# A change to a kernel

A Trainium2 kernel in raw Bass. Each change is traced through the code before it is run; then its result is given, and at the end why.

## The inputs

From the reference program:

~~~python
kernel_name = 'mk_flamingo_gated_d2_seqx_r4_d2bd43'
~~~

The reference program's inputs, by name, type and shape:

~~~text
x: float32 [128, 128, 256]
ctx_1024: float32 [128, 128, 256]
mask_BxSxS2_ik1: int32 [128, 128, 128]
g_xattn: float32 [2]
g_ffn: float32 [2]
L0_ffn_kernel: bfloat16 [256, 256]
L0_ffn_input_scale: float32 [1]
L0_ffn_kernel_scale: float32 [1]
L0_ffn_bias: bfloat16 [256]
L1_xattn_Wq: float32 [256, 256]
L1_xattn_bq: float32 [256]
L1_xattn_Wk: float32 [256, 256]
L1_xattn_bk: float32 [256]
L1_xattn_Wv: float32 [256, 256]
L1_xattn_bv: float32 [256]
L1_xattn_Wo: float32 [256, 256]
L1_xattn_bo: float32 [256]
L1_ffn_weight: float32 [256, 256]
L1_ffn_gamma: float32 [256]
L1_ffn_beta: float32 [256]
~~~

## The kernel

This version passes the check below. Parts that the changes do not touch are left out, as marked.

~~~python
from contextlib import ExitStack
import concourse.bass as bass
from concourse import mybir
FP32 = mybir.dt.float32
BF16 = mybir.dt.bfloat16
I32 = mybir.dt.int32
U32 = mybir.dt.uint32
ALU = mybir.AluOpType
ACT = mybir.ActivationFunctionType
AX = mybir.AxisListType
P = 128
D = 256
H = 16
# ... lines 14 to 16 left out
DC = D // P
# ... lines 18 to 20 left out
RING = 4
UNROLL = 2 * RING
EPS = 1e-5
SCALE = float(DH) ** -0.5
# ... lines 25 to 34 left out
def build(nc, x, ctx, mask, g_xattn, g_ffn, f8_kernel, in_scale, kernel_scale, f8_bias,
          wq, bq, wk, bk, wv, bv, wo, bo, w_tern, gamma, beta, out):
    NB = x.shape[0]
    x_d = x.rearrange("b s d -> s b d")
# ... lines 39 to 44 left out
    with stack:
        def sb(name, shape, dt):
            return stack.enter_context(nc.sbuf_tensor(name, shape, dt))
        def ps(name, shape, dt):
            return stack.enter_context(nc.psum_tensor(name, shape, dt))
        def sem(name):
            return stack.enter_context(nc.semaphore(name))
        X = sb("X", [P, NB * D], FP32)
        identf = sb("identf", [P, P], FP32)
        ident = sb("ident", [P, P], BF16)
        gate = sb("gate", [P, 4], FP32)
        scales = sb("scales", [P, 4], FP32)
        inv_sk = sb("inv_sk", [P, 1], FP32)
        f8_bias_bc = sb("f8_bias_bc", [P, D], BF16)
        f8_w = sb("f8_w", [P, DC, D], BF16)
# ... lines 60 to 68 left out
        eps_col = sb("eps_col", [P, 2], FP32)
        zeros = sb("zeros", [P, D], BF16)
        stat4 = sb("stat4", [P, NB, 2], FP32)
        rstd4 = sb("rstd4", [P, NB], FP32)
        absmax = sb("absmax", [P, NB], FP32)
        QK = [sb(f"QK{n}", [P, G, 2, HG * DH], FP32) for n in range(RING)]
        parts = [sb(f"parts{n}", [P, G * 2 * HG, BLK, DH], BF16) for n in range(2)]
        stk = [sb(f"stk{n}", [P, 2, H, P], BF16) for n in range(2)]
        rest = sb("rest", [P, 2 * D], FP32)
        V = [sb(f"V{n}", [P, H, VW], FP32) for n in range(RING)]
# ... lines 79 to 82 left out
        a_probs = [stk[0][:, n, :, :].rearrange("p h t -> p (h t)").bitcast(FP32)
                   .rearrange("p (h t) -> p h t", h=H // 2) for n in range(2)]
        spare = stk[1][:, :, :, :].rearrange("p w h t -> p (w h t)").bitcast(FP32)
        a_t, a_e = spare[:, 0:2 * D], spare[:, 2 * D:4 * D]
        a_ctx = [spare[:, (4 + n) * D:(5 + n) * D] for n in range(RING)]
        a_xn = [rest[:, n * D:(n + 1) * D] for n in range(2)]
# ... lines 89 to 95 stand in the diff
        stat = [sb(f"stat{n}", [P, 2], FP32) for n in range(RING)]
        rstd = [sb(f"rstd{n}", [P, 2], FP32) for n in range(RING)]
        stat_f = [sb(f"stat_f{n}", [P, 2], FP32) for n in range(2)]
        rstd_f = [sb(f"rstd_f{n}", [P, 2], FP32) for n in range(2)]
        nmax = sb("nmax", [P, H], FP32)
        shift = sb("shift", [P, 2 * H], BF16)
        shift_T = sb("shift_T", [2 * H, P], BF16)
        rden = sb("rden", [P, H], FP32)
        attn = sb("attn", [P, D], FP32)
# ... lines 105 to 111 stand in the diff
        ff_qT = ff_qT2[:, 0:DC, :]
        heads_eo = sb("heads_eo", [P, 2], FP32)
        a_stat = sb("a_stat", [P, 2, 4, 2], FP32)
        a_rstd = sb("a_rstd", [P, 2, 4], FP32)
# ... lines 116 to 121 stand in the diff
        attn_nT = in_T[:, 0:DC, :]
        c_x = [stk[0][:, :, :, :].rearrange("p w h t -> p (w h t)").bitcast(FP32)[:, n * 2 * D:(n + 1) * 2 * D]
               for n in range(RING)]
        c_f = [stk[1][:, 0, n * 8:(n + 1) * 8, :].rearrange("p h t -> p (h t)").bitcast(FP32)
# ... lines 126 to 131 left out
        mask_b = [f8_w[:, n // 2, n % 2 * P:(n % 2 + 1) * P] for n in range(RING)]
        mask_T = [f8_bias_bc[:, n * P:(n + 1) * P] for n in range(2)]
# ... lines 134 to 140 left out
        bank_m = ps("bank_m", [P, 512], FP32)
        bank_tb = [b[:, :].bitcast(BF16) for b in bank_t]
# ... lines 143 to 159 left out
        pool_own = sem("pool_own")
        vec_own = sem("vec_own")
        x_in = [sem(f"x_in{n}") for n in range(UNROLL)]
        ctx_in = [sem(f"ctx_in{n}") for n in range(RING)]
        mask_in = [sem(f"mask_in{n}") for n in range(2)]
        stats_made = sem("stats_made")
        rstd_made = sem("rstd_made")
        xn_made = sem("xn_made")
# ... lines 168 to 171 left out
        v_made = sem("v_made")
# ... lines 173 to 176 left out
        max_read = sem("max_read")
        shift_made = sem("shift_made")
        shift_Td = sem("shift_Td")
        shift_out = sem("shift_out")
        shift_in = sem("shift_in")
        scores = sem("scores")
        probs_made = sem("probs_made")
        attn_made = sem("attn_made")
        attn_out = sem("attn_out")
        attn_back = sem("attn_back")
        attn_read = sem("attn_read")
        fstats_made = sem("fstats_made")
# ... lines 189 to 194 stand in the diff
        attn_x = sem("attn_x")
        x_added = sem("x_added")
        fq_made = sem("fq_made")
        fq_T = sem("fq_T")
        fq_out = sem("fq_out")
        fy_made = sem("fy_made")
# ... lines 201 to 230 left out
        def part(n, b, which=None):
# ... lines 232 to 238 left out
        def steps(run, lo, hi, first, last, engine, close=lambda: None):
# ... lines 240 to 244 left out
            with engine.Fori(first, last - UNROLL + 1, UNROLL) as i:
                for k in range(UNROLL):
# ... lines 247 to 250 left out
        def steps_a(run, engine, close=lambda: None):
            def outside(i):
                run(i, i % UNROLL, lambda off: 0 <= i + off < NB)
                close()
            for i in range(A_LO, A_FIRST):
                outside(i)
            with engine.Fori(A_FIRST, A_LAST - UNROLL + 1, UNROLL) as i:
                for k in range(UNROLL):
                    run(i + k, (A_FIRST + k) % UNROLL, lambda off: True)
# ... lines 260 to 266 stand in the diff
                return X[:, b * D:(b + 1) * D]
            return X[:, bass.ds(b * D, D)]
        def xs2(b):
            if isinstance(b, int):
                return X[:, b * D:(b + 2) * D]
            return X[:, bass.ds(b * D, 2 * D)]
        def at(t, b):
            return t[:, b, :] if isinstance(b, int) else t[:, bass.ds(b, 1), :].rearrange("p o n -> p (o n)")
# ... lines 275 to 281 left out
        def steps_c(run, lo, hi, first, last, engine, close=lambda: None):
            def outside(i):
                run(i, i % RING, lambda off: 0 <= i + off < NB // 2)
# ... lines 285 to 297 left out
        def _(sp):
            for tile, src in ((gate[:, 0:2], rows(g_xattn)), (gate[:, 2:4], rows(g_ffn)),
                              (scales[:, 0:1], rows(in_scale)), (scales[:, 1:2], rows(kernel_scale)),
                              (f8_bias_bc[:, :], rows(f8_bias)),
                              (f8_w[:, :, :], f8_kernel.rearrange("(c p) n -> p c n", p=P)),
# ... lines 303 to 307 left out
                sp.dma_start(tile, src).then_inc(consts_in, 16)
            for n, w in enumerate((wq, wk, wv, wo, w_tern)):
                sp.dma_start(X[:, (NB - 10 + 2 * n) * D:(NB - 8 + 2 * n) * D].rearrange("p (c n) -> p c n", c=DC),
                             w.rearrange("(c p) n -> p c n", p=P)).then_inc(weights_in, 16)
            def step_a(i, k, live):
                if live(3):
                    if live(-1):
                        sp.wait_ge(slot_used, 1)
# ... lines 316 to 323 stand in the diff
            with sp.Fori(A_FIRST, A_LAST - UNROLL + 1, UNROLL) as i:
                for k in range(UNROLL):
                    step_a(i + k, (A_FIRST + k) % UNROLL, lambda off: True)
            for i in range(A_LAST, A_HI):
                step_a(i, i % UNROLL, lambda off, i=i: 0 <= i + off < NB)
            sp.drain().then_inc(pass_ends[0], 1)
            sp.wait_ge(pass_ends[0], 5)
            def step_b(i, k, live):
                if live(4):
                    if live(2):
                        sp.wait_ge(ctx_used, 1)
                        sp.sem_inc(ctx_used, -1)
                    s = k % 2
                    sp.dma_start(ctx_t[s], at(ctx_d, i + 4)).then_inc(ctx_in[s], 16)
                    if live(2):
                        sp.wait_ge(mask_used, 1)
                        sp.sem_inc(mask_used, -1)
                    sp.dma_start(mask_t[k % 2], at(mask_d, i + 4)).then_inc(mask_in[k % 2], 16)
                if live(0):
                    sp.wait_ge(shift_out, 1)
                    sp.sem_inc(shift_out, -1)
                    sp.dma_start(stk[k % 2][SHIFT_ROW:SHIFT_ROW + 2, 0, :, :], shift_T[:, :]).then_inc(shift_in, 16)
            steps(step_b, B_LO, B_HI, B_FIRST, B_LAST, sp)
            sp.drain().then_inc(pass_ends[1], 1)
            sp.wait_ge(pass_ends[1], 5)
            def step_c(i, k):
                sp.wait_ge(x_done, 1)
                sp.sem_inc(x_done, -1)
                sp.dma_start(at2(out_d, 2 * i), at2(x_view, 2 * i)).then_inc(stored[k], 16)
            with sp.Fori(0, NB // 2 - RING + 1, RING) as i:
                for k in range(RING):
                    step_c(i + k, k)
            for k in range(RING):
                sp.wait_ge(stored[k], 16 * (NB // 2 // RING))
        @block.gpsimd
        def _(pool):
            own = [0]
            def mine(ins):
                own[0] += 1
                ins.then_inc(pool_own, 1)
# ... lines 364 to 370 stand in the diff
            mine(nc.gpsimd.memset(ident[:, :], 0.0))
            mine(nc.gpsimd.memset(identf[:, :], 0.0))
            settle()
            for m in (ident, identf):
                nc.gpsimd.affine_select(out=m[:, :], in_=m[:, :], compare_op=ALU.not_equal, fill=1.0, base=0,
                                        pattern=[[-1, P]], channel_multiplier=1).then_inc(ident_made, 1)
            mine(nc.gpsimd.memset(eps_col[:, 0:1], EPS))
            mine(nc.gpsimd.memset(eps_col[:, 1:2], -0.5))
            mine(nc.gpsimd.memset(zeros[:, :], 0.0))
            mine(nc.gpsimd.memset(zero_col[:, :], 0.0))
            mine(nc.gpsimd.memset(sh, 0.0))
# ... lines 382 to 385 left out
            def inverse_root(dst, tmp, var):
                mine(nc.gpsimd.tensor_tensor(tmp, var, eps_col[:, 0:1], ALU.add))
                settle()
                return nc.gpsimd.tensor_tensor(dst, tmp, eps_col[:, 1:2], ALU.pow)
            def split_parts(k2, k4):
                pool.wait_ge(high_made, 1)
                pool.sem_inc(high_made, -1)
                nc.gpsimd.tensor_tensor(rest[:, :].rearrange("p (h d) -> p h d", d=DH),
                                        QK[k4][:, :, :, :].rearrange("p g w (h d) -> p (g w h) d", d=DH),
                                        part(k2, 0), ALU.subtract).then_inc(rest_made, 1)
            def split_low(k2):
                pool.wait_ge(mid_made, 1)
                pool.sem_inc(mid_made, -1)
                nc.gpsimd.tensor_tensor(part(k2, 2), rest[:, :].rearrange("p (h d) -> p h d", d=DH),
# ... lines 400 to 412 stand in the diff
                    pool.sem_inc(in_out, -1)
# ... lines 414 to 419 stand in the diff
                        mine(v_ins)
                        settle()
                        pool.sem_inc(v_made, 1)
# ... lines 423 to 447 stand in the diff
            pool.wait_ge(pass_ends[0], 5)
            def step_b(i, k, live):
                if live(-3):
                    pool.wait_ge(fstats_made, 1)
# ... lines 452 to 454 left out
                if live(3):
                    pool.wait_ge(stats_made, 1)
                    pool.sem_inc(stats_made, -1)
                    s = (k + 3) % RING
                    inverse_root(rstd[s][:, 0:1], rstd[s][:, 1:2], stat[s][:, 1:2]).then_inc(rstd_made, 1)
                if live(-4):
                    pool.wait_ge(last_normed, 1)
                    pool.sem_inc(last_normed, -1)
                    mine(nc.gpsimd.tensor_tensor(ff_t[:, :], ff_t[:, :], gamma_bc[:, :], ALU.mult))
                    settle()
                    nc.gpsimd.tensor_tensor(ff_t[:, :], ff_t[:, :], beta_bc[:, :], ALU.add).then_inc(last_scaled, 1)
# ... lines 466 to 473 left out
            pool.drain().then_inc(pass_ends[1], 1)
            pool.wait_ge(pass_ends[1], 5)
            def step_c(k):
                pool.wait_ge(fq_out, 1)
                pool.sem_inc(fq_out, -1)
                nc.gpsimd.tensor_scalar(c_qT[k % 2].rearrange("p c b t -> p (c b t)"),
                                        c_f[k % 2].rearrange("p c b t -> p (c b t)"), ROUND, ROUND,
                                        ALU.add, ALU.subtract).then_inc(fq_made, 1)
# ... lines 482 to 485 left out
        def _(act):
            act.wait_ge(consts_in, 16 * 16)
            nc.scalar.activation(gate[:, :], gate[:, :], ACT.Tanh).then_inc(gates_made, 1)
# ... lines 489 to 495 left out
            def copy_stack(k2, g, bank=None):
                act.wait_ge(stack_T, g + 1)
                bank = g % 2 if bank is None else bank
                nc.scalar.activation(stk[k2][:, :, g * HG:(g + 1) * HG, :].rearrange("p w h t -> p w (h t)"),
                                     bank_tb[bank].rearrange("p (w n) -> p w n", w=2), ACT.Copy).then_inc(stack_out, 1)
            def exp_group(g):
                act.wait_ge(scores, g + 1)
                nc.scalar.activation(probs[g % 2][:, :, :], bank_exp[g % 2][:, :, :], ACT.Exp,
                                     scale=SCALE).then_inc(probs_made, 1)
            def copy_shift():
                act.wait_ge(shift_Td, 1)
                act.sem_inc(shift_Td, -1)
                nc.scalar.activation(shift_T[:, :], bank_xb[0][0:2 * H, 0:P], ACT.Copy).then_inc(shift_out, 1)
            def copy_attn():
                act.wait_ge(attn_made, 1)
                act.sem_inc(attn_made, -1)
                nc.scalar.activation(attn_T[:, :, :].rearrange("p g t -> p (g t)"), bank_o[:, :], ACT.Copy)\
                  .then_inc(attn_out, 1)
            def high(k2, k4):
                nc.scalar.activation(part(k2, 0), QK[k4][:, :, :, :].rearrange("p g w (h d) -> p (g w h) d", d=DH),
                                     ACT.Copy).then_inc(high_made, 1)
            def mid(k2):
                act.wait_ge(rest_made, 1)
                act.sem_inc(rest_made, -1)
                nc.scalar.activation(part(k2, 1), rest[:, :].rearrange("p (h d) -> p h d", d=DH), ACT.Copy)\
                  .then_inc(mid_made, 1)
            def exp_pair_of(n):
                act.wait_ge(scores, 1)
                act.sem_inc(scores, -1)
                nc.scalar.activation(a_probs[n], exp_pair[:, :, :, :].rearrange("p i h t -> p (i h) t"), ACT.Exp,
                                     scale=SCALE).then_inc(probs_made, 1)
            def normed(dst, b, s, n):
                return nc.scalar.activation(dst, xs(b), ACT.Identity, bias=a_shift[:, s, n:n + 1],
# ... lines 529 to 567 stand in the diff
            act.wait_ge(pass_ends[0], 5)
            def step_b(i, k, live):
                if live(2):
                    act.wait_ge(in_Td, 1)
                    act.sem_inc(in_Td, -1)
                    nc.scalar.activation(in_T[:, :, :].rearrange("p c t -> p (c t)"), bank_t[1][:, :], ACT.Copy)\
# ... lines 574 to 588 left out
                if live(-2):
                    act.wait_ge(cn_T, 1)
                    act.sem_inc(cn_T, -1)
                    nc.scalar.activation(attn_nT.rearrange("p c t -> p (c t)"), bank_m[:, 0:D],
                                         ACT.Copy).then_inc(cn_out, 1)
# ... lines 594 to 597 left out
                if live(0):
# ... lines 599 to 601 left out
                    nc.scalar.activation(mask_T[k % 2], bank_xb[1][:, 0:P], ACT.Copy).then_inc(mask_out, 1)
# ... lines 603 to 610 left out
            act.drain().then_inc(pass_ends[1], 1)
            act.wait_ge(pass_ends[1], 5)
            def step_c(i, k, live):
                if live(2):
                    nc.scalar.activation(c_x[(k + 2) % RING][:, 0:D], xs(2 * i + 4), ACT.Identity,
                                         bias=col(c_shift, 2 * i + 4), scale=col(rstd4, 2 * i + 4))                      .then_inc(c_centred, 1)
                if live(0):
                    act.wait_ge(fq_T, 1)
                    act.sem_inc(fq_T, -1)
                    for c in range(DC):
                        last = nc.scalar.activation(c_f[k % 2][:, c, :, :],
                                                    bank_t[k % 2][:, :].rearrange("p (b c t) -> p c b t", b=2, c=DC)[:, c],
                                                    ACT.Identity, bias=gb_T[:, 1, c:c + 1], scale=gb_T[:, 0, c:c + 1])
                    last.then_inc(fq_out, 1)
            steps_c(step_c, -2, NB // 2, C_FIRST, C_LAST, act)
        @block.vector
        def _(vec):
            own = [0]
            def mine(ins):
                own[0] += 1
                ins.then_inc(vec_own, 1)
                return own[0]
# ... lines 633 to 639 stand in the diff
            v = nc.vector
            mine(v.memset(ones, 1.0))
            mine(v.memset(a_stat[:, :, :, :], 1.0))
            mine(v.memset(bank_o[:, :], 0.0))
            vec.wait_ge(consts_in, 16 * 16)
            mine(v.reciprocal(scales[:, 2:3], scales[:, 0:1]))
            mine(v.reciprocal(inv_sk[:, :], scales[:, 1:2]))
            mine(v.tensor_tensor(scales[:, 3:4], scales[:, 0:1], scales[:, 1:2], ALU.mult))
            settle()
            mine(v.tensor_scalar(scales[:, 3:4], scales[:, 3:4], 1.0 / (F8_UP * F8_DOWN), None, ALU.mult))
# ... lines 650 to 680 left out
            v.reduce_sum(nmax[:, 0:1], absw, AX.X).then_inc(tern_sum, 1)
# ... lines 682 to 695 left out
            v.tensor_tensor(wt, above, below, ALU.subtract).then_inc(tern_sum, 1)
# ... lines 697 to 705 left out
            v.tensor_tensor(alpha[:, :], alpha[:, :], gate[:, 3:4], ALU.mult).then_inc(setup_done, 1)
            hand_back()
            def normed(dst, b, mean, rs):
                return v.tensor_scalar(dst, xs(b), mean, rs, ALU.subtract, ALU.mult)
# ... lines 710 to 721 left out
            def max_group(g):
                vec.wait_ge(max_scores, g + 1)
                last = v.tensor_reduce(nmax[:, g * HG:(g + 1) * HG], bank_max[g % 2][:, :, :], axis=AX.X,
                                       op=ALU.max, negate=True)
                if g < G - 2:
                    last.then_inc(max_read, 1)
                else:
                    mine(last)
            def shift_high():
                vec.sem_inc(max_scores, -G)
                settle()
                return mine(v.tensor_copy(shift[:, 0:H], nmax[:, :]))
            def shift_low(n_hi):
                settle(n_hi)
                v.tensor_tensor(shift[:, H:2 * H], nmax[:, :], shift[:, 0:H], ALU.subtract).then_inc(shift_made, 1)
            bank_oh = bank_o[:, :].rearrange("p (h c) -> p h c", h=H)
            def attn_normed():
                return v.tensor_tensor(attn[:, :].rearrange("p (h d) -> p h d", d=DH), bank_oh[:, :, 0:DH],
# ... lines 740 to 801 stand in the diff
                                         ALU.mult))
                    settle()
                    mine(v.tensor_scalar(a_e.bitcast(U32), a_t.bitcast(U32), EXPONENT, None, ALU.bitwise_and))
                    settle()
                    v.tensor_scalar(a_e, a_e, F8_LEAST, F8_ROUND, ALU.max, ALU.mult).then_inc(grid_made, 1)
            steps_a(step_a, vec, hand_back)
            vec.drain().then_inc(pass_ends[0], 1)
# ... lines 809 to 816 left out
            def step_b(i, k, live):
# ... lines 818 to 835 left out
                if live(-3):
                    settle(n_bnf)
                    v.bn_aggr(stat_f[nxt][:, :], st6f[:, :]).then_inc(fstats_made, 1)
# ... lines 839 to 842 left out
                if live(3):
                    n_bn = mine(v.bn_stats(st6[:, :], xs(i + 3)))
                if live(-2):
                    settle(n_rden)
                    attn_normed().then_inc(cn_made, 1)
                if live(3):
                    settle(n_bn)
                    v.bn_aggr(stat[s3][:, :], st6[:, :]).then_inc(stats_made, 1)
                if live(-4):
# ... lines 852 to 857 left out
                    normed(ff_t[:, :], i - 4, stat_f[here][:, 0:1], rstd_f[here][:, 0:1]).then_inc(last_normed, 1)
# ... lines 859 to 881 left out
                if live(0):
                    max_group(3)
                    n_hi = shift_high()
                if live(2):
                    vec.wait_ge(v_proj, 1)
                    vec.sem_inc(v_proj, -1)
                    v.tensor_tensor(V[s2][:, :, 0:DH], bank_t[1][:, 0:D].rearrange("p (h d) -> p h d", d=DH),
                                    bv_bc[:, :].rearrange("p (h d) -> p h d", d=DH), ALU.add).then_inc(qkv_read, 1)
# ... lines 890 to 894 left out
                if live(3):
                    vec.wait_ge(rstd_made, 1)
                    vec.sem_inc(rstd_made, -1)
                    normed(xn, i + 3, stat[s3][:, 0:1], rstd[s3][:, 0:1]).then_inc(xn_made, 1)
# ... lines 899 to 903 left out
                if live(1):
                    vec.wait_ge(last_T, 1)
                    vec.sem_inc(last_T, -1)
                    v.tensor_copy(stk[nxt][:, :, (G - 1) * HG:, :].rearrange("p w h t -> p w (h t)"),
                                  bank_tb[1].rearrange("p (w n) -> p w n", w=2)).then_inc(last_out, 1)
# ... lines 909 to 916 left out
            v.tensor_reduce(nmax[:, 0:1], absmax[:, :], axis=AX.X, op=ALU.max).then_inc(scale_in, 1)
# ... lines 918 to 928 left out
            vec.drain().then_inc(pass_ends[1], 1)
            vec.wait_ge(pass_ends[1], 5)
            def c_step(i, k, live):
                if live(-1):
                    vec.wait_ge(fy_made, 1)
                    vec.sem_inc(fy_made, -1)
                    v.scalar_tensor_tensor(xs_pair(2 * i - 2), bank_y[(k + 3) % RING],
                                           nmax[:, 4:5], xs_pair(2 * i - 2), ALU.mult, ALU.add).then_inc(x_done, 1)
                if live(2):
                    v.tensor_scalar(c_x[(k + 2) % RING][:, D:2 * D], xs(2 * i + 5), col(rstd4, 2 * i + 5),
                                    col(c_shift, 2 * i + 5), ALU.mult, ALU.add).then_inc(c_centred_v, 1)
            steps_c(c_step, -2, NB // 2 + 1, C_FIRST, C_LAST, vec)
        @block.tensor
        def _(pe):
            pe.wait_ge(ident_made, 2)
            pe.wait_ge(weights_in, 16 * 5)
            mm = nc.tensor.matmul
# ... lines 946 to 958 left out
            mm(bank_m[:, 0:1], ones, nmax[:, 0:1], start=True, stop=True).then_inc(tern_tot, 1)
            pe.wait_ge(tern_sum, 2)
            mm(bank_m[:, 1:3], ones, nmax[:, 3:5], start=True, stop=True).then_inc(tern_tot, 1)
# ... lines 962 to 964 left out
            def max_group(k2, g, masked=None):
                if g >= 2:
                    pe.wait_ge(max_read, g - 1)
# ... lines 968 to 976 left out
            def exp_group(k2, g, masked=None):
                if g >= 2:
                    pe.wait_ge(probs_made, g - 1)
# ... lines 980 to 988 left out
            def weigh_group(k4, g):
                pe.wait_ge(probs_made, g + 1)
# ... lines 991 to 994 left out
                if g == G - 1:
                    last.then_inc(attn_made, 1)
            def stack_group(k2, g, bank, copied, signal=stack_T):
                if copied:
                    pe.wait_ge(stack_out, copied)
                for w in range(2):
                    for j in range(HG):
                        n = w * HG + j
                        last = nc.tensor.transpose(
                            bank_tb[bank][:, n * P:(n + 1) * P],
                            parts[k2][:, (g * 2 + w) * HG + j, :, :].rearrange("p b d -> p (b d)"), ident[:, :])
                last.then_inc(signal, 1)
            def shift_transpose():
                pe.wait_ge(shift_made, 1)
                pe.sem_inc(shift_made, -1)
                pe.wait_ge(max_read, G - 2)
                pe.sem_inc(max_read, -(G - 2))
                nc.tensor.transpose(bank_xb[0][0:2 * H, 0:P], shift[:, :], ident[:, :]).then_inc(shift_Td, 1)
            def attn_transpose():
                pe.wait_ge(attn_out, 1)
                pe.sem_inc(attn_out, -1)
# ... lines 1016 to 1027 stand in the diff
                            last = mm(max_pair[:, r % 2, 2 * c:2 * c + 2, :], U[now][32 * r:32 * r + 32, c, :],
                                      UM[now][32 * r:32 * r + 32, DC + c, :, :],
                                      start=True, stop=True, skip_group_check=True)
                        if c == DC - 1:
                            last.then_inc(max_scores, 1)
                    if before is not None:
                        for r in (hi, hi + 1):
                            last = mm(exp_pair[:, r % 2, 2 * c:2 * c + 2, :], U[before][32 * r:32 * r + 32, DC + c, :],
                                      UM[before][32 * r:32 * r + 32, c, :, :],
                                      start=False, stop=True, skip_group_check=True)
                        if c == DC - 1:
                            last.then_inc(scores, 1)
            def weigh_pair(k4, n):
                pe.wait_ge(probs_made, 1)
                pe.sem_inc(probs_made, -1)
                for c in range(DC):
                    for j in range(HG):
                        r, e = 2 * n + j // 2, j % 2
                        last = mm(bank_o[32 * j:32 * j + VW, (2 * c + n) * P:(2 * c + n + 1) * P],
                                  V[k4][:, 8 * c + 2 * r + e, :], a_probs[n][:, r % 2 * HG + 2 * c + e, :],
                                  start=True, stop=True)
# ... lines 1049 to 1065 stand in the diff
                    pe.sem_inc(xn_made, -1)
                    pe.wait_ge(ctx_in[s], 16)
                    pe.sem_inc(ctx_in[s], -16)
                    for n in range(2 * DC):
                        src = (a_xn[(k + 1) % 2], a_ctx[s])[n // DC]
# ... lines 1071 to 1112 stand in the diff
            def step_b(i, k, live):
                here, nxt, last4 = k % 2, (k + 1) % 2, (k + 3) % RING
                if live(0):
                    pe.wait_ge(last_out, 1)
                    pe.sem_inc(last_out, -1)
                if live(2):
                    s = k % 2
                    pe.wait_ge(xn_made, 1)
                    pe.sem_inc(xn_made, -1)
# ... lines 1122 to 1203 left out
                if live(-1):
                    weigh_group(last4, 3)
                    pe.sem_inc(probs_made, -G)
            steps(step_b, B_LO, B_HI, B_FIRST, B_LAST, pe)
            pe.drain().then_inc(pass_ends[1], 1)
            pe.wait_ge(pass_ends[1], 5)
            def step_c(i, k, live):
# ... lines 1211 to 1219 left out
                if live(0):
                    pe.wait_ge(fq_made, 1)
                    pe.sem_inc(fq_made, -1)
# ... lines 1223 to 1226 left out
                    last.then_inc(fy_made, 1)
# ... lines 1228 to 1247 left out
~~~

## The check

Each version is built for the chip and then run in the instruction-level simulator with its race detector on. The run must end, and the outputs must be finite and agree with the reference within bounds. A version can fail by a data race, a semaphore race, a deadlock, NaN or inf, wrong values, a read of memory that it has not written, or a refusal by the build. The simulator fills memory that was never written with NaN and refuses most reads of bytes that still belong to an earlier tile.

## Change 1, to the kernel above

~~~diff
--- before.py
+++ after.py
@@ -89,7 +89,7 @@
         probs_b = [t[:, :, :].rearrange("p h t -> p (h t)").bitcast(BF16) for t in probs]
         sh = probs_b[0][:, 0:4 * P]
         ones_b = probs_b[0][:, 4 * P:5 * P]
-        sh_T = probs_b[1][:, 0:4 * P]
+        sh_T = [probs_b[1][:, n * 4 * P:(n + 1) * 4 * P] for n in range(2)]
         attn_T = sb("attn_T", [P, G, P], FP32)
         st6 = sb("st6", [P, 6], FP32)
         st6f = sb("st6f", [P, 6], FP32)
@@ -105,7 +105,7 @@
         ff_xy = sb("ff_xy", [P, 2, D], BF16)
         ff_t = sb("ff_t", [P, D], FP32)
         ff_e = sb("ff_e", [P, D], FP32)
-        a_y = ff_t[:, :].bitcast(BF16).rearrange("p (b n) -> p b n", b=2)
+        a_y = [t[:, :].bitcast(BF16).rearrange("p (b n) -> p b n", b=2) for t in (ff_t, ff_e)]
         ff_qq = sb("ff_qq", [P, 2, D], BF16)
         ff_q = [ff_qq[:, n, :] for n in range(2)]
         ff_qT2 = sb("ff_qT2", [P, 2 * DC, P], BF16)
@@ -116,6 +116,7 @@
         a_shift = sb("a_shift", [P, 2, 4], FP32)
         a_var = sb("a_var", [P, 4], FP32)
         zero_col = sb("zero_col", [P, 1], FP32)
+        a_nmax = sb("a_nmax", [P, 2, H], FP32)
         xn = ff_xy[:, :, :].rearrange("p c n -> p (c n)").bitcast(FP32)
         ctx_t = [QK[2][:, :, :, :].rearrange("p g w n -> p (g w n)")[:, n * D:(n + 1) * D] for n in range(2)]
         in_T = QK[3][:, :, :, :].rearrange("p g w n -> p g (w n)")
@@ -189,6 +190,8 @@
         frstd_made = sem("frstd_made")
         grid_made = sem("grid_made")
         norm_made = sem("norm_made")
+        stats_read = sem("stats_read")
+        y_used = sem("y_used")
         fx_made = sem("fx_made")
         m_made = sem("m_made")
         y_out = sem("y_out")
@@ -260,7 +263,7 @@
                 close()
             for i in range(A_LAST, A_HI):
                 outside(i)
-        A_LO, A_HI, A_FIRST, A_LAST = -6, NB + 5, 6, 6 + (NB - 12) // UNROLL * UNROLL
+        A_LO, A_HI, A_FIRST, A_LAST = -7, NB + 9, 12, 12 + (NB - 20) // UNROLL * UNROLL
         B_LO, B_HI, B_FIRST, B_LAST = -4, NB + 4, 4, 4 + (NB - 8) // UNROLL * UNROLL
         def xs(b):
             if isinstance(b, int):
@@ -316,8 +319,8 @@
                         sp.sem_inc(slot_used, -1)
                     s = (k + 3) % RING
                     sp.dma_start(a_ctx[s], at(ctx_d, i + 3)).then_inc(ctx_in[s], 16)
-                if live(6):
-                    sp.dma_start(xs(i + 6), at(x_d, i + 6)).then_inc(x_in[(k + 6) % UNROLL], 16)
+                if live(7):
+                    sp.dma_start(xs(i + 7), at(x_d, i + 7)).then_inc(x_in[(k + 7) % UNROLL], 16)
             for i in range(A_LO, A_FIRST):
                 step_a(i, i % UNROLL, lambda off, i=i: 0 <= i + off < NB)
             sp.wait_ge(tern_made, 1)
@@ -364,7 +367,8 @@
             def settle():
                 pool.wait_ge(pool_own, own[0])
             def hand_back():
-                mine(pool.drain())
+                if not own[0]:
+                    return
                 pool.wait_ge(pool_own, own[0])
                 pool.sem_inc(pool_own, -own[0])
                 own[0] = 0
@@ -400,13 +404,21 @@
                                         part(k2, 1), ALU.subtract).then_inc(low_made, 1)
             def step_a(i, k, live):
                 odd = k % 2 == 1
-                if odd and live(-5):
-                    pool.wait_ge(grid_made, 1)
-                    pool.sem_inc(grid_made, -1)
-                    mine(nc.gpsimd.tensor_tensor(a_t, a_t, a_e, ALU.add))
+                if odd and (live(3) or live(-5)):
+                    s = k // 2 % 2
+                    pool.wait_ge(stats_made, 1)
+                    pool.sem_inc(stats_made, -1)
+                    mine(nc.gpsimd.tensor_tensor(a_var[:, :], a_stat[:, s, :, 1],
+                                                 eps_col[:, 0:1].broadcast_to([P, 4]), ALU.add))
+                    mine(nc.gpsimd.tensor_tensor(a_shift[:, s, :], zero_col[:, 0:1].broadcast_to([P, 4]),
+                                                 a_stat[:, s, :, 0], ALU.subtract))
                     settle()
-                    nc.gpsimd.tensor_tensor(ff_qq[:, :, :].rearrange("p b n -> p (b n)"), a_t, a_e, ALU.subtract)\
-                      .then_inc(fq_made, 1)
+                    pool.sem_inc(stats_read, 1)
+                    mine(nc.gpsimd.tensor_tensor(a_rstd[:, s, :], a_var[:, :],
+                                                 eps_col[:, 1:2].broadcast_to([P, 4]), ALU.pow))
+                    settle()
+                    nc.gpsimd.tensor_tensor(a_shift[:, s, :], a_shift[:, s, :], a_rstd[:, s, :], ALU.mult)\
+                      .then_inc(norm_made, 1)
                 if live(1):
                     s = (k + 1) % RING
                     pool.wait_ge(in_out, 1)
@@ -414,6 +426,11 @@
                     mine(nc.gpsimd.tensor_scalar(UM[s][:, :, 0, :], U[s], heads_eo[:, 0:1], 0.0, ALU.mult, ALU.add))
                     nc.gpsimd.tensor_scalar(UM[s][:, :, 1, :], U[s], heads_eo[:, 1:2], 0.0, ALU.mult, ALU.add)\
                       .then_inc(m_made, 1)
+                if live(-3):
+                    pool.wait_ge(attn_x, 1)
+                    pool.sem_inc(attn_x, -1)
+                    nc.gpsimd.tensor_tensor(xs(i - 3), xs(i - 3), attn[:, :], ALU.add).then_inc(x_added, 1)
+                if live(1):
                     v_ins = nc.gpsimd.tensor_scalar(V[s][:, :, 0:DH], a_ctx[s].rearrange("p (h d) -> p h d", d=DH),
                                                     gate[:, 0:1], 0.0, ALU.mult, ALU.add)
                     if live(5):
@@ -423,25 +440,13 @@
                         pool.sem_inc(slot_used, 1)
                     else:
                         v_ins.then_inc(v_made, 1)
-                if live(-2):
-                    pool.wait_ge(attn_x, 1)
-                    pool.sem_inc(attn_x, -1)
-                    pool.sem_inc(attn_read, 1)
-                    nc.gpsimd.tensor_tensor(xs(i - 2), xs(i - 2), attn[:, :], ALU.add).then_inc(x_added, 1)
-                if odd and (live(3) or live(-3)):
-                    s = k // 2 % 2
-                    pool.wait_ge(stats_made, 1)
-                    pool.sem_inc(stats_made, -1)
-                    mine(nc.gpsimd.tensor_tensor(a_var[:, :], a_stat[:, s, :, 1],
-                                                 eps_col[:, 0:1].broadcast_to([P, 4]), ALU.add))
-                    mine(nc.gpsimd.tensor_tensor(a_shift[:, s, :], zero_col[:, 0:1].broadcast_to([P, 4]),
-                                                 a_stat[:, s, :, 0], ALU.subtract))
+                if not odd and live(-6):
+                    pool.wait_ge(grid_made, 1)
+                    pool.sem_inc(grid_made, -1)
+                    mine(nc.gpsimd.tensor_tensor(a_t, a_t, a_e, ALU.add))
                     settle()
-                    mine(nc.gpsimd.tensor_tensor(a_rstd[:, s, :], a_var[:, :],
-                                                 eps_col[:, 1:2].broadcast_to([P, 4]), ALU.pow))
-                    settle()
-                    nc.gpsimd.tensor_tensor(a_shift[:, s, :], a_shift[:, s, :], a_rstd[:, s, :], ALU.mult)\
-                      .then_inc(norm_made, 1)
+                    nc.gpsimd.tensor_tensor(ff_qq[:, :, :].rearrange("p b n -> p (b n)"), a_t, a_e, ALU.subtract)\
+                      .then_inc(fq_made, 1)
             hand_back()
             steps_a(step_a, pool, hand_back)
             pool.drain().then_inc(pass_ends[0], 1)
@@ -529,39 +534,42 @@
                                             scale=a_rstd[:, s, n:n + 1])
             def step_a(i, k, live):
                 odd = k % 2 == 1
-                if live(-1):
-                    act.wait_ge(shift_Td, 1)
-                    act.sem_inc(shift_Td, -1)
-                    nc.scalar.activation(sh_T, bank_tb[1][:, 0:4 * P], ACT.Copy).then_inc(shift_out, 1)
+                if live(-2):
+                    exp_pair_of(1)
                 if live(1):
                     act.wait_ge(in_Td, 1)
                     act.sem_inc(in_Td, -1)
                     nc.scalar.activation(U[(k + 1) % RING].rearrange("p c t -> p (c t)"), bank_t[0][:, :], ACT.Copy)\
                       .then_inc(in_out, 1)
                 if live(-1):
-                    exp_pair_of(1)
+                    act.wait_ge(shift_Td, 1)
+                    act.sem_inc(shift_Td, -1)
+                    nc.scalar.activation(sh_T[(k + 1) % 2], bank_tb[1][:, 0:4 * P], ACT.Copy).then_inc(shift_out, 1)
+                if not odd and live(-8):
+                    if live(-12):
+                        act.wait_ge(y_used, 1)
+                        act.sem_inc(y_used, -1)
+                    act.wait_ge(fy_made, 1)
+                    act.sem_inc(fy_made, -1)
+                    nc.scalar.activation(a_y[k // 2 % 2].rearrange("p b n -> p (b n)"), bank_m[:, :], ACT.Copy,
+                                         scale=scales[:, 3:4]).then_inc(y_out, 1)
+                if odd and (live(3) or live(-5)):
+                    act.wait_ge(norm_made, 1)
+                    act.sem_inc(norm_made, -1)
                 if odd and live(-5):
+                    normed(ff_xy[:, 0, :], i - 5, k // 2 % 2, 0)
+                    normed(ff_xy[:, 1, :], i - 4, k // 2 % 2, 1).then_inc(fx_made, 1)
+                if not odd and live(2):
+                    for n in range(2):
+                        normed(a_xn[n], i + 2 + n, (k // 2 + 1) % 2, 2 + n).then_inc(xn_made, 1)
+                if live(-2):
+                    exp_pair_of(0)
+                if odd and live(-7):
                     act.wait_ge(fq_T, 1)
                     act.sem_inc(fq_T, -1)
                     nc.scalar.activation(ff_qT2[:, :, :].rearrange("p c t -> p (c t)"), bank_tb[1][:, 4 * P:8 * P],
                                          ACT.Copy, scale=F8_UP).then_inc(fq_out, 1)
-                if not odd and (live(2) or live(-4)):
-                    act.wait_ge(norm_made, 1)
-                    act.sem_inc(norm_made, -1)
-                s = (k // 2 + 1) % 2
-                if live(2):
-                    normed(a_xn[k % 2], i + 2, s, 2 + k % 2).then_inc(xn_made, 1)
-                if not odd and live(-4):
-                    normed(ff_xy[:, 0, :], i - 4, s, 0)
-                    normed(ff_xy[:, 1, :], i - 3, s, 1).then_inc(fx_made, 1)
-                if live(-1):
-                    exp_pair_of(0)
-                if odd and live(-5):
-                    act.wait_ge(fy_made, 1)
-                    act.sem_inc(fy_made, -1)
-                    nc.scalar.activation(a_y.rearrange("p b n -> p (b n)"), bank_m[:, :], ACT.Copy,
-                                         scale=scales[:, 3:4]).then_inc(y_out, 1)
-                if live(-1):
+                if live(-2):
                     copy_attn()
             steps_a(step_a, act)
             act.drain().then_inc(pass_ends[0], 1)
@@ -633,7 +641,8 @@
             def settle(n=None):
                 vec.wait_ge(vec_own, own[0] if n is None else n)
             def hand_back():
-                mine(vec.drain())
+                if not own[0]:
+                    return
                 vec.wait_ge(vec_own, own[0])
                 vec.sem_inc(vec_own, -own[0])
                 own[0] = 0
@@ -740,62 +749,76 @@
                                        rden[:, :].rearrange("p (h o) -> p h o", o=1).broadcast_to([P, H, DH]),
                                        ALU.mult)
             sh_v = sh.rearrange("p (b i r) -> p i b r", b=4, i=4)
-            def max_pair_of(n):
+            def max_pair_of(n, k2):
                 vec.wait_ge(max_scores, 1)
                 vec.sem_inc(max_scores, -1)
-                return v.tensor_reduce(nmax[:, n * H // 2:(n + 1) * H // 2],
+                return v.tensor_reduce(a_nmax[:, k2, n * H // 2:(n + 1) * H // 2],
                                        max_pair[:, :, :, :].rearrange("p i h t -> p (i h) t"), axis=AX.X,
                                        op=ALU.max, negate=True)
             def step_a(i, k, live):
                 odd = k % 2 == 1
-                s = k // 2 % 2
-                if live(0):
-                    max_pair_of(0).then_inc(max_read, 1)
-                if live(-2):
+                s, n = (k + 1) // 2 % 2, (k + 1) % 2
+                if live(0):
+                    max_pair_of(0, k % 2).then_inc(max_read, 1)
+                if live(-3):
                     vec.wait_ge(attn_back, 1)
                     vec.sem_inc(attn_back, -1)
                     n_rden = mine(v.reciprocal(rden[:, :], bank_oh[:, :, DH]))
-                if live(4):
-                    vec.wait_ge(x_in[(k + 4) % UNROLL], 16)
-                    vec.sem_inc(x_in[(k + 4) % UNROLL], -16)
-                    n_bn = mine(v.bn_stats(st6[:, :], xs(i + 4)))
-                if live(-2):
+                if live(5):
+                    vec.wait_ge(x_in[(k + 5) % UNROLL], 16)
+                    vec.sem_inc(x_in[(k + 5) % UNROLL], -16)
+                    n_bn = mine(v.bn_stats(st6[:, :], xs(i + 5)))
+                if live(-3):
                     settle(n_rden)
-                    attn_normed().then_inc(attn_x, 1)
-                if live(4):
+                    attn_normed().then_inc(attn_read, 1)
+                if odd and (live(5) or live(-3)) and (live(1) or live(-7)):
+                    vec.wait_ge(stats_read, 1)
+                    vec.sem_inc(stats_read, -1)
+                if live(5):
                     settle(n_bn)
-                    mine(v.bn_aggr(a_stat[:, s, 2 + k % 2, :], st6[:, :]))
-                if not odd and live(-6):
+                    last = v.bn_aggr(a_stat[:, s, 2 + n, :], st6[:, :])
+                    if live(-3):
+                        last.then_inc(attn_x, 1)
+                    else:
+                        mine(last)
+                elif live(-3):
+                    mine(v.drain())
+                    settle()
+                    vec.sem_inc(attn_x, 1)
+                if live(0):
+                    n_max = mine(max_pair_of(1, k % 2))
+                    settle(n_max)
+                    vec.sem_inc(max_read, 1)
+                    n_hi = mine(v.tensor_copy(sh_v[:, :, :, 0], a_nmax[:, k % 2, :].rearrange("p (i b) -> p i b", i=4)))
+                y = a_y[(k // 2 + 1) % 2]
+                if not odd and live(-10):
                     vec.wait_ge(y_out, 1)
                     vec.sem_inc(y_out, -1)
-                    n_y = mine(v.tensor_tensor(a_y, a_y, f8_bias_bc[:, :].rearrange("p (b n) -> p b n", b=1)
+                    n_y = mine(v.tensor_tensor(y, y, f8_bias_bc[:, :].rearrange("p (b n) -> p b n", b=1)
                                                .broadcast_to([P, 2, D]), ALU.add))
-                    settle(n_y)
-                    mine(v.scalar_tensor_tensor(xs2(i - 6), a_y.rearrange("p b n -> p (b n)"), gate[:, 2:3],
-                                                xs2(i - 6), ALU.mult, ALU.add))
-                if live(0):
-                    n_max = mine(max_pair_of(1))
-                    settle(n_max)
-                    n_hi = mine(v.tensor_copy(sh_v[:, :, :, 0], nmax[:, :].rearrange("p (i b) -> p i b", i=4)))
-                if live(-2):
+                if live(-3):
                     vec.wait_ge(x_added, 1)
                     vec.sem_inc(x_added, -1)
-                    n_bn = mine(v.bn_stats(st6f[:, :], xs(i - 2)))
+                    n_bn = mine(v.bn_stats(st6f[:, :], xs(i - 3)))
+                if not odd and live(-10):
+                    settle(n_y)
+                    v.scalar_tensor_tensor(xs2(i - 10), y.rearrange("p b n -> p (b n)"), gate[:, 2:3],
+                                           xs2(i - 10), ALU.mult, ALU.add).then_inc(y_used, 1)
                 if live(0):
                     settle(n_hi)
-                    v.tensor_tensor(sh_v[:, :, :, 1], nmax[:, :].rearrange("p (i b) -> p i b", i=4),
+                    v.tensor_tensor(sh_v[:, :, :, 1], a_nmax[:, k % 2, :].rearrange("p (i b) -> p i b", i=4),
                                     sh_v[:, :, :, 0], ALU.subtract).then_inc(shift_made, 1)
-                if live(-2):
+                if live(-3):
                     settle(n_bn)
-                    last = v.bn_aggr(a_stat[:, s, k % 2, :], st6f[:, :])
+                    last = v.bn_aggr(a_stat[:, s, n, :], st6f[:, :])
                     if odd:
+                        mine(last)
+                    else:
                         last.then_inc(stats_made, 1)
-                    else:
-                        mine(last)
-                elif odd and live(4):
+                elif not odd and live(5):
                     settle()
                     vec.sem_inc(stats_made, 1)
-                if not odd and live(-4):
+                if odd and live(-5):
                     vec.wait_ge(fx_made, 1)
                     vec.sem_inc(fx_made, -1)
                     mine(v.tensor_scalar(a_t, ff_xy[:, :, :].rearrange("p b n -> p (b n)"), scales[:, 2:3], None,
@@ -1016,12 +1039,12 @@
                 for g in range(G):
                     last = nc.tensor.transpose(bank_o[:, g * P:(g + 1) * P], attn_T[:, g, :], identf[:, :])
                 last.then_inc(attn_back, 1)
-            def fill(n, now, before):
+            def fill(n, now, before, ring):
                 lo, hi = 2 * n, 2 * (1 - n)
                 if before is not None:
                     for r in (hi, hi + 1):
                         mm(exp_pair[:, r % 2, :, :], ones_b[32 * r:32 * r + 32, :],
-                           sh_T[32 * r:32 * r + 32, :], start=True, stop=False, skip_group_check=True)
+                           sh_T[ring][32 * r:32 * r + 32, :], start=True, stop=False, skip_group_check=True)
                 for c in range(DC):
                     if now is not None:
                         for r in (lo, lo + 1):
@@ -1049,17 +1072,17 @@
                 return last
             def step_a(i, k, live):
                 odd = k % 2 == 1
-                now, last4 = k % RING, (k + 3) % RING
+                now = k % RING if live(0) else None
+                before = (k + 2) % RING if live(-2) else None
                 if live(0):
                     pe.wait_ge(m_made, 1)
                     pe.sem_inc(m_made, -1)
                 if live(-1):
-                    pe.wait_ge(shift_made, 1)
-                    pe.sem_inc(shift_made, -1)
-                    for b in range(4):
-                        last = nc.tensor.transpose(bank_tb[1][:, b * P:(b + 1) * P], sh[:, b * P:(b + 1) * P],
-                                                   ident[:, :])
-                    last.then_inc(shift_Td, 1)
+                    pe.wait_ge(max_read, 1)
+                    pe.sem_inc(max_read, -1)
+                fill(0, now, before, k % 2)
+                if live(-3):
+                    attn_transpose()
                 if live(1):
                     s = (k + 1) % RING
                     pe.wait_ge(xn_made, 1)
@@ -1071,42 +1094,47 @@
                         last = nc.tensor.transpose(bank_t[0][:, n * P:(n + 1) * P],
                                                    src[:, (n % DC) * P:(n % DC + 1) * P], identf[:, :])
                     last.then_inc(in_Td, 1)
+                if not odd and live(-8):
+                    pe.wait_ge(fq_out, 1)
+                    pe.sem_inc(fq_out, -1)
+                if live(-1):
+                    pe.wait_ge(shift_made, 1)
+                    pe.sem_inc(shift_made, -1)
+                    for b in range(4):
+                        last = nc.tensor.transpose(bank_tb[1][:, b * P:(b + 1) * P], sh[:, b * P:(b + 1) * P],
+                                                   ident[:, :])
+                    last.then_inc(shift_Td, 1)
+                if not odd and live(-8):
+                    for b in range(2):
+                        for c in range(DC):
+                            last = mm(bank_m[:, b * D:(b + 1) * D], ff_qT2[:, DC * b + c, :], f8_w[:, c, :],
+                                      start=c == 0, stop=c == DC - 1)
+                    last.then_inc(fy_made, 1)
+                if live(0):
+                    pe.wait_ge(max_read, 1)
+                    pe.sem_inc(max_read, -1)
+                if live(-2):
+                    pe.wait_ge(probs_made, 1)
+                fill(1, now, before, k % 2)
                 if live(-1):
                     pe.wait_ge(shift_out, 1)
                     pe.sem_inc(shift_out, -1)
-                fill(0, now if live(0) else None, last4 if live(-1) else None)
+                if live(-3):
+                    pe.wait_ge(attn_read, 1)
+                    pe.sem_inc(attn_read, -1)
                 if live(-2):
-                    attn_transpose()
-                if odd and live(-5):
+                    pe.wait_ge(v_made, 1)
+                    pe.sem_inc(v_made, -1)
+                    weigh_pair((k + 2) % RING, 1)
+                if odd and live(-7):
                     pe.wait_ge(fq_made, 1)
                     pe.sem_inc(fq_made, -1)
                     for n in range(2 * DC):
                         last = nc.tensor.transpose(bank_tb[1][:, (4 + n) * P:(5 + n) * P],
                                                    ff_qq[:, n // DC, n % DC * P:(n % DC + 1) * P], ident[:, :])
                     last.then_inc(fq_T, 1)
-                if live(0):
-                    pe.wait_ge(max_read, 1)
-                    pe.sem_inc(max_read, -1)
-                if live(-1):
-                    pe.wait_ge(probs_made, 1)
-                fill(1, now if live(0) else None, last4 if live(-1) else None)
                 if live(-2):
-                    pe.wait_ge(attn_read, 1)
-                    pe.sem_inc(attn_read, -1)
-                if live(-1):
-                    pe.wait_ge(v_made, 1)
-                    pe.sem_inc(v_made, -1)
-                    weigh_pair(last4, 1)
-                if odd and live(-5):
-                    pe.wait_ge(fq_out, 1)
-                    pe.sem_inc(fq_out, -1)
-                    for b in range(2):
-                        for c in range(DC):
-                            last = mm(bank_m[:, b * D:(b + 1) * D], ff_qT2[:, DC * b + c, :], f8_w[:, c, :],
-                                      start=c == 0, stop=c == DC - 1)
-                    last.then_inc(fy_made, 1)
-                if live(-1):
-                    weigh_pair(last4, 0).then_inc(attn_made, 1)
+                    weigh_pair((k + 2) % RING, 0).then_inc(attn_made, 1)
             steps_a(step_a, pe)
             pe.drain().then_inc(pass_ends[0], 1)
             pe.wait_ge(pass_ends[0], 5)
~~~

### Trace

1. Inventory.
 - `sh_T` becomes two 4P slices of `probs_b[1]`; `a_y` becomes two views (`ff_t`, `ff_e`); `a_nmax` is new (128 bytes); `stats_read` and `y_used` are new.
 - A pass range: -7..NB+8, loop from 12. SP loads x seven ahead on `x_in[(k+7)%8]`.
 - `hand_back` in pool and vec loses its drain.
 - Pool: stats moves first; then UM, x add at i-3, V, and the even quantise at i-6 writing `ff_qq`.
 - Act: exp at i-2, `sh_T` ring, even y copy at i-8, odd `ff_xy`, both `a_xn` on even steps, odd fq copy at i-7.
 - Vec: stats at i+5, attention at i-3, y at i-10, quantise on odd i-5.
 - PE: `fill` takes a ring; the order is rearranged; fq transposes on odd i-7, `bank_m` on even i-8.

2. Ranges and views. The loop starts at 12, so `live(-12)` holds; its last step is at most NB-9, so `live(7)` holds. The index (12+k)%8 matches the parity of i+k. The last y write is at i=NB+8, batches NB-2 and NB-1. `ff_e` is 256 FP32, or 512 BF16, so 2×256 fits. `probs[1]` matches a 512-FP32 bank, so 8P BF16 holds two slices. SP writes x slots up to 18 before `tern_made`, against weights from NB-10 = 118.

3. Does `stats_read` guard `a_stat`? Vec at i=-5 (k=3) and -4 (k=4) uses s=0; -3 and -2 use s=1; -1 reuses s=0. Pool at -3 (k=5) has s=0, reads both columns, settles, then does `pool.sem_inc(stats_read, 1)`. Vec's first wait is at -1, where `live(1)` first holds. Waits run over odd -1..NB+1, increments over odd -3..NB+3, so two are left unused. `stats_made` is raised on even -4..NB+2 and consumed on odd -3..NB+3: equal counts.

4. Is `sh_T` right? Act step j writes slot (j+1)%2 for batch j-1; PE step j+1 calls `fill` with ring (j+1)%2 and before=j-1. PE waited `shift_out` at step j. The overwrite two steps later follows `shift_Td`, after the earlier fills on PE. `sh` is rewritten at vec i+1 only after `max_scores` from fill(1), which PE issues behind the transposes. Closed by matmul program order, as the Trainium skill's TensorE page states.

5. `max_read`: two increments a step; PE takes the second of i-1 before fill(0) and the first of i before fill(1). `exp_pair`: fill(1) waits for probs of pair 1, and the next fill(0) follows `weigh_pair(…, 0)`, which waited for pair 0. Both banks close.

6. `bank_t[1]` is shared by shift (0:4P) and fq (4P:8P). Even PE steps take `fq_out` before the shift transposes; odd fq transposes come after `shift_out`. `bank_m` at even i is rewritten after `fq_out` of act i-1, behind act's y copy at i-2. No collision there.

7. `attn_x` rides on the `bn_aggr` behind `attn_normed`. The Trainium skill calls the Vector queue strict FIFO, and the later instruction's completion stands for the earlier; without `live(5)` a drain plus settle raises it instead. `attn` is rewritten only after vec waited `x_added`. V slot (i+1)%4 last held batch i-3, weighed at PE i-1, and `attn_x` at pool i follows that, ahead of the V write.

8. `a_xn`: act at even i writes both after its U copy of step i, whose `in_Td` follows PE's read of batch i+1. `y_used`: act at 12 uses slot 0, which vec at 10 released; waits 12..NB+6, increments 10..NB+8. These close. No wait cycle appears: pool i needs vec i-1, act i and vec i, and act reaches `norm_made` after pool's first block.

9. Who keeps pool from overwriting `ff_qq` while PE reads it? Pool writes at even i (i-6 live: 6..NB+4). PE reads at odd i+1:
 `last = nc.tensor.transpose(bank_tb[1][:, (4 + n) * P:(5 + n) * P], ff_qq[...]`
 Pool's next write is at i+2. First trip: written at 6, read at PE 7, rewritten at 8. Pool 8 first waits `attn_x` (`live(-3)`), raised by vec 8 after `attn_back` from PE 8's `attn_transpose()`, behind PE 7's transposes. Ordered; a middle trip is identical.

10. Last trip: write at pool NB+2, read at PE NB+3, rewrite at pool NB+4. At NB+4, `live(-3)` asks NB+1 < NB and is false, so no `attn_x`. Pool's other waits:
 - `grid_made` comes from vec NB+3.
 - Vec NB+3 waits `fx_made`; its attention, statistics and shift branches are dead.
 - Act NB+3 raises `fx_made` after `norm_made`, and only later executes `if odd and live(-7): act.wait_ge(fq_T, 1)`.
 - `norm_made` comes from pool NB+3, which waits `stats_made` from vec NB+2.
 - The newest PE events behind these are `attn_back` and `fy_made` of PE step NB+2.

 PE NB+3 itself waits only `fq_made` before the transposes, as `live(0)`, `live(-1)`, `live(-2)` and `live(-3)` are all dead.

11. Could another edge supply it? Pool's `settle` and `hand_back` count only `pool_own`; vec's count only `vec_own`. Act's `fq_T` wait of NB+3 lies behind `fx_made` in act's queue, so it orders nothing before it. The old order had act wait `fq_T` on an odd step ahead of the even step's `fx_made`; the move removes that edge. So PE's read of `ff_qq` for batches NB-4 and NB-3 and pool's subtract for NB-2 and NB-1 have no path between them.

12. Other tail places. `ff_qT2` at act NB+5 waits `fq_T` of PE NB+5, behind the mm of NB+4: ordered. `ff_xy` at act NB+3 follows vec NB+1 through `stats_made`: ordered. `a_t` at vec NB+3 follows pool NB+2 through `norm_made`: ordered.

13. Weighing. Values, indices and waits come out consistent, and in likely timing PE reads well before pool's rewrite, so numbers would probably stay right. The missing order at the last pair holds on every schedule for a detector that follows semaphore edges. The forecast is a data race on `ff_qq` near the end of the first pass; a pass remains possible only if the detector judges by actual overlap.

Verdict before the run: it fails with a data race (chance of passing: 24 in 100).

### Result

The version failed with a data race.

~~~text
RaceCondition: Single-core race (core 0)
WRITE(ff_qq) without proper synchronization with prior op READ(ff_qq) which is PE instruction #6663, but this WRITE is only synchronized with PE instructions through #6662.
Prior Instruction I-8976 :  PE Matmult out=[dt.bfloat16@bank_t1_set+512:[[1024, 128], [1, 128]]] in=[dt.bfloat16@ident_set:[[128, 128], [1, 128]], dt.bfloat16@ff_qq_set:[[512, 128], [1, 128]]] start_tensor_calc=True stop_tensor_calc=True is_transpose=True tile_size=(128, 128) tile_position=(0, 0) 
Current Instruction I-1379 :  PL TensorTensor wait:S[pool_own]>=1 out=[dt.bfloat16@ff_qq_set:[[512, 128], [1, 512]]] in=[dt.float32@stk1_set:[[2048, 128], [1, 512]], dt.float32@stk1_set+512:[[2048, 128], [1, 512]]] op=AluOpType.subtract  update:S[fq_made]++1
~~~

## Trying a fix

Steps 10 and 11 found this. PE #6663, the transpose reading `ff_qq_set` into `bank_t1_set+512`, is the read at NB+3; I-1379, the Pool subtract updating `fq_made`, is the write at NB+4. Its order stops at PE #6662.

~~~diff
--- before.py
+++ after.py
@@ -193,4 +193,5 @@
         stats_read = sem("stats_read")
         y_used = sem("y_used")
+        qq_read = sem("qq_read")
         fx_made = sem("fx_made")
         m_made = sem("m_made")
@@ -442,4 +443,7 @@
                         v_ins.then_inc(v_made, 1)
                 if not odd and live(-6):
+                    if live(-8):
+                        pool.wait_ge(qq_read, 1)
+                        pool.sem_inc(qq_read, -1)
                     pool.wait_ge(grid_made, 1)
                     pool.sem_inc(grid_made, -1)
@@ -568,4 +572,6 @@
                     act.wait_ge(fq_T, 1)
                     act.sem_inc(fq_T, -1)
+                    if live(-5):
+                        act.sem_inc(qq_read, 1)
                     nc.scalar.activation(ff_qT2[:, :, :].rearrange("p c t -> p (c t)"), bank_tb[1][:, 4 * P:8 * P],
                                          ACT.Copy, scale=F8_UP).then_inc(fq_out, 1)
~~~

Act passes on the completed transposes after its `fq_T` wait, and Pool waits for that before rewriting `ff_qq`. Increments run over odd 7..NB+3 and waits over even 8..NB+4, so the counts match. Pool waits only for the preceding step, whose transposes need the earlier `fq_made`, so no cycle appears. One more semaphore is needed. A tail race hidden by the first remains the main risk. Chance of passing: 85 in 100.

The patched version passed the check.

The pass confirms that the last rewrite of `ff_qq` was the gap; the patched version was not run on a chip. The patch cures the fault, and the change keeps its new step order. It costs one semaphore and a little more order: the wait also precedes the `a_t` add, which does not touch `ff_qq`, and it goes through act's queue.

## Why change 1 failed

The rule comes from the message: a write needs a synchronised path from another engine's earlier read. Before the change, act waited `fq_T` on the odd step, ahead of the next even step's `fx_made`, and so ordered every rewrite through `grid_made`.

The Trainium skill's architecture page calls unsynchronised access by parallel engines a real hazard, so the values on a chip could come out wrong. Whether the timing on a chip ever reaches the overlap was not tried.

The trace in hindsight. Steps 9 to 11 decided it, and they hold: step 9 found `attn_x` as the protection, step 10 showed `live(-3)` dead at NB+4, and step 11 named the removed `fq_T` edge.

Step 2's size for `probs[1]` rested on a left-out line, and step 13's timing on a guess. The result settles that the detector follows semaphore order. The pass of the patched version settles, for the simulator, the doubts of steps 3 to 8 and 12, whose lines it keeps.

To carry over. When a software-pipelined pass is reordered, check each buffer's reuse in the last trips, where `live(...)` switches off waits that ordered it by accident, and look for a moved wait that used to stand before the signal now relied on.
